# A change to a kernel

A Trainium2 kernel in raw Bass. Each change is traced through the code before it is run; then its result is given, and at the end why.

## The inputs

From the reference program:

~~~python
kernel_name = 'mk_cond_resid_d2_seqx_r8_5a005d'
~~~

The reference program's inputs, by name, type and shape:

~~~text
x: float32 [16, 128, 256]
cond_2048: float32 [16, 256]
L0_cond_W_ih: float32 [256, 768]
L0_cond_W_hh: float32 [256, 768]
L0_cond_b_ih: float32 [768]
L0_cond_b_hh: float32 [768]
L1_cond_ada_w: float32 [256, 1536]
L1_cond_ada_b: float32 [1536]
L1_cond_qkv_w: float32 [256, 6144]
L1_cond_qkv_b: float32 [6144]
L1_cond_out_w: float32 [2048, 256]
L1_cond_out_b: float32 [256]
L1_cond_ffn_w1: float32 [256, 1024]
L1_cond_ffn_b1: float32 [1024]
L1_cond_ffn_w2: float32 [1024, 256]
L1_cond_ffn_b2: float32 [256]
~~~

## The kernel

This version passes the check below. Parts that the changes do not touch are left out, as marked.

~~~python
import concourse.bass as bass
from concourse import mybir
from contextlib import ExitStack
import math
P = 128
B, T, D = 16, 128, 256
KD = D // P
GATES = 3 * D
GM = GATES // P
H, DH = 16, 128
INNER = H * DH
MLP = 4 * D
FM = MLP // P
ADA = 6 * D // P
QUAD = 4
NG = B // QUAD
N = QUAD * T
BS = 8
NBL = T // BS
GB = KD * B
assert BS * B == P
EPS = 1e-6
SCALE = DH ** -0.5
CH = 1536
PIECE = CH // 3
WCOLS = (3 * INNER * KD + H * D + KD * MLP + FM * D)
NC = -(-WCOLS // CH)
assert NC == NBL - 2
LAG = 3
EARLY = 2
BI, BH, BA, BQ = 0, GM, 2 * GM, 2 * GM + ADA
BV = BQ + 2 * H
BO = BQ + 3 * H
B1 = BO + KD
B2 = B1 + FM
NB = B2 + KD
SH1, SC1, G1, SH2, SC2, G2 = (i * KD for i in range(6))
def build(nc, x, cond, W_ih, W_hh, b_ih, b_hh, ada_w, ada_b, qkv_w, qkv_b, out_w, out_b,
          f1_w, f1_b, f2_w, f2_b, out):
    f32, f16 = mybir.dt.float32, mybir.dt.float16
    ALU, ACT, AX = mybir.AluOpType, mybir.ActivationFunctionType, mybir.AxisListType
    ctx = ExitStack()
    with ctx:
        def sb(name, shape, dt=f32, scope=ctx):
            return scope.enter_context(nc.sbuf_tensor(name, shape, dt))
        def sem(name):
            return ctx.enter_context(nc.semaphore(name))
        ident = sb("ident", [P, P])
        ident16 = sb("ident16", [P, P], f16)
# ... lines 50 to 52 left out
        ada = sb("ada", [P, ADA, B])
# ... lines 54 to 62 left out
        adaw = sb("adaw", [P, KD, 6 * D], f32, gru)
# ... lines 64 to 67 left out
        wih_hi = sb("wih_hi", [P, KD, GATES], f16, gru)
        wih_lo = sb("wih_lo", [P, KD, GATES], f16, gru)
# ... lines 70 to 77 left out
        xb_hi = sb("xb_hi", [P, KD, P], f16, gru)
        xb_lo = sb("xb_lo", [P, KD, P], f16, gru)
        grz = [sb(f"grz{i}", [P, 2, BS, 2 * GB], f16, gru) for i in (0, 1)]
# ... lines 81 to 93 left out
        xnb = sb("xnb", [P, D], f32, gru)
        ym = sb("ym", [P, KD, P], f32, gru)
# ... lines 96 to 99 left out
        part = sb("part", [P, 3, QUAD])
# ... lines 101 to 130 left out
        bank = [ctx.enter_context(nc.psum_tensor(f"bank{i}", [P, 512], f32)) for i in range(8)]
        AT_O = KD * 3 * INNER
# ... lines 133 to 138 left out
        def sems(names):
            return [sem(n) for n in names.split()]
# ... lines 141 to 147 left out
        xt_T, xt_32, xt_hi, xt_lo, rz_mm, nb_mm, rz_hi, nb_hi, rz_lo, nb_lo = sems(
            "xt_T xt_32 xt_hi xt_lo rz_mm nb_mm rz_hi nb_hi rz_lo nb_lo")
        xrb_ok, xr_ok, lb_T, lb_nat, lb_st, lb_a, lb_b, lb_c, lb_r, lb_xn, lb_B, lb_m, lb_y, lb_hi, lb_lo = sems(
            "xrb_ok xr_ok lb_T lb_nat lb_st lb_a lb_b lb_c lb_r lb_xn lb_B lb_m lb_y lb_hi lb_lo")
# ... lines 152 to 165 left out
        per_k, half, heads = 3 * INNER // CH, CH // 2, CH // D
# ... lines 167 to 174 left out
        assert len(chunks) == NC
        def cols(at, n):
            return slice(at, at + n) if isinstance(at, int) else bass.ds(at, n)
        @block.sync
        def _(sp):
            for at, src, n in ((BI, b_ih, GM), (BH, b_hh, GM), (BA, ada_b, ADA), (BQ, qkv_b, 3 * H), (BO, out_b, KD),
                               (B1, f1_b, FM), (B2, f2_b, KD)):
                sp.dma_start(brow[at:at + n, :], src.rearrange("(n p) -> n p", p=P)).then_inc(rows_in, 16)
            sp.dma_start(crow[:, :], cond).then_inc(rows_in, 16)
            for n, w in enumerate((W_ih, W_hh)):
                sp.dma_start(wg32[:, n, :, :], w.rearrange("(k p) c -> p k c", p=P)).then_inc(gatew_in, 16)
            def load_x(n):
                for t in range(BS):
                    sp.dma_start(xin[t * B:(t + 1) * B, :], x[:, n * BS + t, :]).then_inc(x_in, 16)
            def load_chunk(c):
                if c >= 2:
                    sp.wait_ge(chunk_lo, 3 * (c - 1))
                for at, src in chunks[c]:
                    n = math.prod(src.shape[1:])
                    dst = stage[:, c % 2, at:at + n]
                    sp.dma_start(dst if len(src.shape) == 2 else dst.rearrange("p (a b) -> p a b", a=src.shape[1]),
                                 src).then_inc(stage_in[c % 2], 16)
            load_x(0)
            sp.dma_start(adaw[:, :, :], ada_w.rearrange("(k p) c -> p k c", p=P)).then_inc(adaw_in, 16)
            for c in (0, 1):
                load_chunk(c)
# ... lines 201 to 215 left out
        def _(pool):
            nc.gpsimd.memset(ident[:, :], 0.0).then_inc(ident0, 1)
            pool.wait_ge(ident0, 1)
            nc.gpsimd.affine_select(out=ident[:, :], in_=ident[:, :], compare_op=ALU.not_equal, fill=1.0, base=0,
                                    pattern=[[-1, P]], channel_multiplier=1).then_inc(ident_ok, 1)
            pool.wait_ge(ident_ok, 1)
            nc.gpsimd.tensor_copy(ident16[:, :], ident[:, :]).then_inc(const_ok, 1)
            nc.gpsimd.memset(nhalf[:, :], -0.5).then_inc(const_ok, 1)
            mul, add, sub = ALU.mult, ALU.add, ALU.subtract
            gtt, gts = nc.gpsimd.tensor_tensor, nc.gpsimd.tensor_scalar
            def x_low(n):
                pool.wait_ge(xt_hi, n + 1)
                pool.wait_ge(xt_32, n + 1)
                gtt(xb_lo[:, :, :], x32[:, n % 2, :, :], xb_hi[:, :, :], sub).then_inc(xt_lo, 1)
            def keep_rows(n):
                pool.wait_ge(xrb_ok, KD * (n + 1))
                nc.gpsimd.tensor_copy(xr[:, :, :, cols(n * BS, BS)].rearrange("p k b t -> p k t b"),
                                      xrb[:, :, :].rearrange("p k (t b) -> p k t b", b=B)).then_inc(xr_ok, 1)
            def row_stats(n):
# ... lines 235 to 243 left out
                pool.wait_ge(lb_b, n + 1)
                gts(lb[:, 4:5], lb[:, 4:5], 0.25, None, mul).then_inc(lb_c, 1)
                pool.wait_ge(lb_c, 2 * n + 1)
                gtt(lb[:, 6:7], lb[:, 4:5], lb[:, 5:6], add).then_inc(lb_c, 1)
                pool.wait_ge(lb_c, 2 * n + 2)
                gtt(lb[:, 7:8], lb[:, 6:7], nhalf[:, 0:1], ALU.pow).then_inc(lb_r, 1)
            def y_low(n):
                pool.wait_ge(lb_hi, n + 1)
                at = cols(n * BS, BS)
                gtt(y_lo[:, :, :, at].rearrange("p k b t -> p k t b"),
                    yb[:, :, :].rearrange("p k (t b) -> p k t b", b=B),
                    y_hi[:, :, :, at].rearrange("p k b t -> p k t b"), sub).then_inc(lb_lo, 1)
            def split_chunk(c):
                for i in range(min(3, (WCOLS - c * CH) // PIECE)):
                    at = slice(c * CH + i * PIECE, c * CH + (i + 1) * PIECE)
                    pool.wait_ge(chunk_hi, 3 * c + i + 1)
                    gtt(w_lo[:, at], stage[:, c % 2, i * PIECE:(i + 1) * PIECE], w_hi[:, at], sub
                        ).then_inc(chunk_lo, 1)
# ... lines 262 to 273 left out
            def norm_in(g):
                pool.wait_ge(o_res, g + 1)
                if not (isinstance(g, int) and g == 0):
                    pool.wait_ge(ln_T, g)
                nc.gpsimd.tensor_copy(tin[:, :, :, :].rearrange("p j k t -> p k j t"),
                                      xr2[:, :, cols(g * QUAD, QUAD), :]).then_inc(ln_in, 1)
            def norm_rstd(g):
                pool.wait_ge(ln_ve, g + 1)
                gtt(rstd[:, :], veps[:, :], nhalf[:, 0:QUAD], ALU.pow).then_inc(ln_rstd, 1)
            def norm_low(g):
                pool.wait_ge(ln_hi, g + 1)
                quad = cols(g * QUAD, QUAD)
                gtt(y_lo[:, :, quad, :].rearrange("p k j t -> p j k t"), yf[:, :, :, :],
                    y_hi[:, :, quad, :].rearrange("p k j t -> p j k t"), sub).then_inc(ln_lo, 1)
            def sum_rest(g):
                quad = cols(g * QUAD, QUAD)
                pool.wait_ge(o_res, g + 1)
                for k in range(KD):
                    gtt(xr[:, k, quad, :], xr[:, k, quad, :],
                        gb2[:, k, quad].unsqueeze(2).broadcast_to([P, QUAD, T]), add).then_inc(rest_a, 1)
                pool.wait_ge(rest_a, g * KD + KD)
                gtt(xr[:, :, quad, :], xr[:, :, quad, :], xr2[:, :, quad, :], add).then_inc(rest_ok, 1)
# ... lines 296 to 304 left out
            sum_rest(NG - 1)
        @block.tensor
        def _(pe):
            def product(ps, w, a, start, stop):
                mm = nc.tensor.matmul
                mm(ps, w[0], a[0], start=start, stop=False, skip_group_check=True)
                mm(ps, w[1], a[0], start=False, stop=False, skip_group_check=True)
                return mm(ps, w[0], a[1], start=False, stop=stop, skip_group_check=True)
            def x_block_T(n):
                pe.wait_ge(x_in, (n + 1) * (16 * BS))
                if not (isinstance(n, int) and n == 0):
                    pe.wait_ge(xt_hi, n)
                    pe.wait_ge(xt_32, n)
                for k in range(KD):
                    mm = nc.tensor.transpose(bank[1][:, k * P:(k + 1) * P], xin[:, k * P:(k + 1) * P], ident[:, :])
                mm.then_inc(xt_T, 1)
            def x_bias(n, rz):
                cut = BS * 2 * GB
                ps, at, last_read = (bank[2], slice(0, cut), rz_lo) if rz else (bank[3], slice(cut, None), nb_lo)
                if not (isinstance(n, int) and n == 0):
                    pe.wait_ge(last_read, 2 * n if rz else n)
                for half, first in ((bx_hi, True), (bx_lo, False)):
                    nc.tensor.matmul(ps[:, 0:cut if rz else cut // 2], ident16[:, :], half[:, at], start=first,
                                     stop=False, skip_group_check=True)
            def x_tile(n, m):
                if m == 4:
                    pe.wait_ge(xt_lo, n + 1)
                ps, i, width = (bank[2], m, 4 * B) if m < 4 else (bank[3], m - 4, 2 * B)
                ps = ps[:, 0:BS * width].rearrange("p (t c) -> p t c", c=width)[:, :, i * B:(i + 1) * B]
                w = slice(m * P, (m + 1) * P)
                for k in range(KD):
                    mm = product(ps, (wih_hi[:, k, w], wih_lo[:, k, w]), (xb_hi[:, k, :], xb_lo[:, k, :]), False,
                                 k == KD - 1)
                if m in (3, 5):
                    mm.then_inc(nb_mm if m == 5 else rz_mm, 1)
            def rows_T(n):
                pe.wait_ge(xrb_ok, (n + 1) * KD)
                for k in range(KD):
                    mm = nc.tensor.transpose(bank[4][:, k * P:(k + 1) * P], xrb[:, k, :], ident[:, :])
                mm.then_inc(lb_T, 1)
            def rows_back(n):
                pe.wait_ge(lb_xn, n + 1)
                for k in range(KD):
                    mm = nc.tensor.transpose(bank[5][:, k * P:(k + 1) * P], xnb[:, k * P:(k + 1) * P], ident[:, :])
                mm.then_inc(lb_B, 1)
            pe.wait_ge(ident_ok, 1)
            pe.wait_ge(rows_in, 16 * 8)
            nc.tensor.transpose(bank[0][:, 0:NB], brow[:, :], ident[0:NB, 0:NB])
            for k in range(KD):
                mm = nc.tensor.transpose(bank[0][:, P + k * B:P + (k + 1) * B], crow[:, k * P:(k + 1) * P],
                                         ident[0:B, 0:B])
            mm.then_inc(small_T, 1)
            x_block_T(0)
            pe.wait_ge(bx_ok, 1)
            pe.wait_ge(const_ok, 1)
            pe.wait_ge(wg_lo, 1)
            x_bias(0, False)
            for m in (4, 5):
                x_tile(0, m)
            x_bias(0, True)
            for m in range(4):
                x_tile(0, m)
            pe.wait_ge(wg_lo, 2)
            def modulation(tiles):
                for m in tiles:
                    for k in range(KD):
                        mm = nc.tensor.matmul(bank[5][:, m * B:(m + 1) * B], adaw[:, k, m * P:(m + 1) * P],
                                              condT[:, k, :], start=(k == 0), stop=(k == KD - 1))
                if tiles[-1] == ADA - 1:
                    mm.then_inc(ada_mm, 1)
            pe.wait_ge(bn_ok, 2)
            rb, hb, zb = bank[0], bank[6], bank[7]
            hb2 = hb[:, 0:2 * GB].rearrange("p (j s) -> p j s", s=2)
            def gru_step(r, par, s):
                t1 = r * BS + (s + 1)
                if s == 0:
                    pe.wait_ge(rz_lo, r * 2 + 1)
                    pe.wait_ge(nb_lo, r + 1)
                if s == BS // 2:
                    pe.wait_ge(rz_lo, r * 2 + 2)
                pe.wait_ge(oz_ok, t1)
                for ps, c in ((rb, 0), (zb, GB)):
                    for i in (0, 1):
                        nc.tensor.matmul(ps[:, 0:GB], ident16[:, :], grz[i][:, par, s, c:c + GB], start=(i == 0),
                                         stop=False, skip_group_check=True)
                pe.wait_ge(npre_ok, t1)
                for i in (0, 1):
                    nc.tensor.matmul(hb[:, 0:2 * GB], ident16[:, :], gnb[i][:, par, s, :, :], start=(i == 0),
                                     stop=False, skip_group_check=True)
                pe.wait_ge(hhi_ok, t1)
                r_sums = (0, lambda m: rb[:, m * B:(m + 1) * B])
                hn_sums = (4, lambda m: hb2[:, m * B:(m + 1) * B, 0])
                z_sums = (2, lambda m: zb[:, m * B:(m + 1) * B])
                def gate(sums, high):
                    m0, out = sums
                    for m in range(2):
                        for k in range(KD):
                            w = slice((m0 + m) * P, (m0 + m + 1) * P)
                            a = h_hi[:, k * B:(k + 1) * B, 1] if high else h_lo[:, k * B:(k + 1) * B]
                            for half in (whh_hi, whh_lo) if high else (whh_hi,):
                                mm = nc.tensor.matmul(out(m), half[:, k, w], a, start=False, stop=not high,
                                                      skip_group_check=True)
                    return mm
                gate(r_sums, True)
                gate(hn_sums, True)
                pe.wait_ge(hlo_ok, t1)
                gate(r_sums, False).then_inc(r_mm, 1)
                gate(hn_sums, False).then_inc(hn_mm, 1)
                gate(z_sums, True)
                gate(z_sums, False).then_inc(z_mm, 1)
            def gru_block(r, par, rows, ahead):
                for s in range(BS):
                    gru_step(r, par, s)
                    if ahead:
                        if s == 0:
                            x_block_T(r + 1)
                        elif s == 1:
                            x_bias(r + 1, False)
                        elif s == 2:
                            x_bias(r + 1, True)
                        elif s == 3:
                            x_tile(r + 1, 4)
                            x_tile(r + 1, 5)
                        elif s == 4:
                            x_tile(r + 1, 0)
                            x_tile(r + 1, 1)
                        elif s == 5:
                            x_tile(r + 1, 2)
                            x_tile(r + 1, 3)
                    if rows and s == 2:
                        rows_T(r - 1)
                    if rows and s == 5:
                        rows_back(r - 1)
                    if not rows and s < 7:
                        pe.wait_ge(adaw_in, 16)
                        modulation({0: (0, 1), 1: (2, 3), 2: (4, 5), 3: (6,), 4: (7,), 5: (8,), 6: (9, 10, 11)}[s])
            gru_block(0, 0, False, True)
            with pe.Fori(1, NBL - 2, 2) as r:
                gru_block(r, 1, True, True)
                gru_block(r + 1, 0, True, True)
            gru_block(NBL - 1, 1, True, False)
            rows_T(NBL - 1)
            rows_back(NBL - 1)
            pe.wait_ge(lb_lo, NBL)
            pe.wait_ge(chunk_lo, WCOLS // PIECE)
            def norm_rows(g, base=6):
                pe.wait_ge(ln_in, g + 1)
                if not (isinstance(g, int) and g == 0):
                    pe.wait_ge(ln_y, g)
                for i in range(QUAD * KD):
                    j, k = i // KD, i % KD
                    at = (j % 2 * KD + k) * P
                    mm = nc.tensor.transpose(bank[base + j // 2][:, at:at + P], tin[:, j, k, :], ident[:, :])
                mm.then_inc(ln_T, 1)
            def norm_back(g, base=6):
                pe.wait_ge(ln_xn, g + 1)
                for i in range(QUAD * KD):
                    j, k = i // KD, i % KD
                    at = (j % 2 * KD + k) * P
                    mm = nc.tensor.transpose(bank[base + j // 2][:, at:at + P], xn[:, j, k * P:(k + 1) * P], ident[:, :])
                mm.then_inc(ln_B, 1)
            def project_out(g, head, first, last):
                pe.wait_ge(a_l, g * H + (head + 1))
                for k in range(KD):
                    w = cols(head * D + k * P, P)
                    mm = product(bank[6 + k][:, :], (wo_hi[:, w], wo_lo[:, w]), (aT_hi[:, :], aT_lo[:, :]),
                                 first, last)
                if last:
                    mm.then_inc(o_mm, 1)
            def step(g, i, u, new=True, old=True, add=None):
                done = g * H + i
                some = not (isinstance(done, int) and done == 0)
                quad = cols(g * QUAD, QUAD)
                y = [(y_hi[:, k, quad, :], y_lo[:, k, quad, :]) for k in range(KD)]
                if old:
                    pe.wait_ge(s_pn, done - 1)
                    for j in range(QUAD):
                        mm = nc.tensor.transpose(bank[4][:, j * T:(j + 1) * T], pn[:, u, j, :], ident[:, :])
                    mm.then_inc(p_T, 1)
                if new:
# ... lines 485 to 525 left out
            def middle(g):
                step(g, LAG, LAG % 2, add=(g, 0, True, False))
                with pe.Fori(LAG + 1, H - 1, 2) as i:
                    for u in (0, 1):
                        step(g, i + u, u, add=(g, i + (u - LAG), False, False))
# ... lines 531 to 542 left out
            def up(g, m):
                first = isinstance(g, int) and g == 0
                quad = cols(g * QUAD, QUAD)
                if m == 0:
                    pe.wait_ge(ln_lo, g + 1)
                if not (first and m < 2):
                    pe.wait_ge(f_gelu, g * FM + (m - 1))
                w = slice(m * P, (m + 1) * P)
                for k in range(KD):
                    mm = product(bank[m % 2][:, :], (w1_hi[:, k, w], w1_lo[:, k, w]),
                                 (y_hi[:, k, quad, :], y_lo[:, k, quad, :]), k == 0, k == KD - 1)
                mm.then_inc(f_up, 1)
            def down(g, m):
                pe.wait_ge(f_lo, g * FM + (m + 1))
                if m == 0 and not (isinstance(g, int) and g == 0):
                    pe.wait_ge(f_out, g * QUAD)
                for k in range(KD):
                    w, a = slice(k * P, (k + 1) * P), m % 2
                    mm = product(bank[4 + k][:, :], (w2_hi[:, m, w], w2_lo[:, m, w]),
                                 (hid_hi[:, a, :], hid_lo[:, a, :]), m == 0, m == FM - 1)
                mm.then_inc(f_down, 1)
            def rows_out(g):
                for j in range(QUAD):
                    pe.wait_ge(f_out, g * QUAD + (j + 1))
                    if j >= 2:
                        pe.wait_ge(y_nat, g * QUAD + (j - 1))
                    for k in range(KD):
                        mm = nc.tensor.transpose(bank[2 + j % 2][:, k * P:(k + 1) * P], yT[:, k, j, :], ident[:, :])
                    mm.then_inc(y_T, 1)
            def tiles_to_end(g, normalise):
                for m in range(EARLY, FM):
                    up(g, m)
                    down(g, m - 1)
                    if normalise and m == EARLY:
                        norm_rows(g + 1)
                    if normalise and m == EARLY + 3:
                        norm_back(g + 1)
            up(0, 0)
            up(0, 1)
            down(0, 0)
            with pe.Fori(0, NG - 1) as g:
# ... lines 584 to 588 left out
                down(g + 1, 0)
            tiles_to_end(NG - 1, False)
            down(NG - 1, FM - 1)
            rows_out(NG - 1)
        @block.scalar
        def _(act):
            copy, ident_f = ACT.Copy, ACT.Identity
            def x_full(n, par):
                act.wait_ge(xt_T, n + 1)
                if not (isinstance(n, int) and n < 2):
                    act.wait_ge(xrb_ok, (n - 1) * KD)
                nc.scalar.activation(x32[:, par, :, :], bank[1][:, 0:D].rearrange("p (k c) -> p k c", k=KD),
                                     copy).then_inc(xt_32, 1)
            def x_high(n):
                act.wait_ge(xt_T, n + 1)
                nc.scalar.activation(xb_hi[:, :, :], bank[1][:, 0:D].rearrange("p (k c) -> p k c", k=KD),
                                     copy).then_inc(xt_hi, 1)
            def rz_high(n, par):
                act.wait_ge(rz_mm, n + 1)
                nc.scalar.activation(grz[0][:, par, :, :], bank[2][:, :].rearrange("p (t c) -> p t c", t=BS), copy
                                     ).then_inc(rz_hi, 1)
            def nb_high(n, par):
                act.wait_ge(nb_mm, n + 1)
                nc.scalar.activation(gnb[0][:, par, :, :, 1], bank[3][:, 0:BS * GB].rearrange("p (t c) -> p t c", t=BS),
                                     copy).then_inc(nb_hi, 1)
            def rows_full(n):
                act.wait_ge(lb_T, n + 1)
                nc.scalar.activation(natb[:, :], bank[4][:, 0:D], copy).then_inc(lb_nat, 1)
            def y_high(n):
                act.wait_ge(lb_y, n + 1)
                for k in range(KD):
                    op = nc.scalar.activation(y_hi[:, k, :, cols(n * BS, BS)].rearrange("p b t -> p t b"),
                                              yb[:, k, :].rearrange("p (t b) -> p t b", b=B), copy)
                op.then_inc(lb_hi, 1)
            def piece_high(r, par, i):
                if i == 0:
                    act.wait_ge(stage_in[1 - par], (r + par) * 16)
                nc.scalar.activation(w_hi[:, cols((r - 1) * CH + i * PIECE, PIECE)],
                                     stage[:, 1 - par, i * PIECE:(i + 1) * PIECE], copy).then_inc(chunk_hi, 1)
            act.wait_ge(npre_ok, 1)
            nc.scalar.activation(zg[:, :], zr[:, :, 0], ACT.Sigmoid).then_inc(oz_ok, 1)
            act.wait_ge(gatew_in, 32)
            nc.scalar.activation(wih_hi[:, :, :], wg32[:, 0, :, :], copy).then_inc(wg_hi, 1)
            x_high(0)
            x_full(0, 0)
            nc.scalar.activation(whh_hi[:, :, :], wg32[:, 1, :, :], copy).then_inc(wg_hi, 1)
            act.wait_ge(bn_ok, 1)
            nb_high(0, 0)
            rz_high(0, 0)
            def gru_block(r, par, rows, ahead):
                for s in range(BS):
                    t1 = r * BS + (s + 1)
                    act.wait_ge(r_mm, t1)
                    nc.scalar.activation(zr[:, :, 1], bank[0][:, 0:GB], ACT.Sigmoid).then_inc(r_ok, 1)
                    act.wait_ge(z_mm, t1)
                    nc.scalar.activation(zg[:, :], bank[7][:, 0:GB], ACT.Sigmoid).then_inc(z_ok, 1)
                    nc.scalar.activation(zz[:, :, 1], bank[7][:, 0:GB], ACT.Sigmoid, scale=-1.0).then_inc(oz_ok, 1)
                    act.wait_ge(npre_ok, t1 + 1)
                    nc.scalar.activation(nu[:, :, 0], npre[:, :, 1], ACT.Tanh).then_inc(n_ok, 1)
                    if ahead:
                        if s == 0:
                            x_high(r + 1)
                        elif s == 1:
                            x_full(r + 1, 1 - par)
                        elif s == 4:
                            nb_high(r + 1, 1 - par)
                        elif s == 5:
                            rz_high(r + 1, 1 - par)
                    if rows and s == 2:
                        rows_full(r - 1)
                    if rows and ahead and s in (3, 4, 6):
                        piece_high(r, par, {3: 0, 4: 1, 6: 2}[s])
                    if rows and s == 7:
                        y_high(r - 1)
            gru_block(0, 0, False, True)
            with act.Fori(1, NBL - 2, 2) as r:
                gru_block(r, 1, True, True)
                gru_block(r + 1, 0, True, True)
            gru_block(NBL - 1, 1, True, False)
            rows_full(NBL - 1)
            y_high(NBL - 1)
            def norm_high(g):
                act.wait_ge(ln_y, g + 1)
                nc.scalar.activation(y_hi[:, :, cols(g * QUAD, QUAD), :].rearrange("p k j t -> p j k t"),
                                     yf[:, :, :, :], copy).then_inc(ln_hi, 1)
            def gate_out(g):
                act.wait_ge(o_mm, g + 1)
                for k in range(KD):
                    for j in range(QUAD):
                        b = g * QUAD + j
                        op = nc.scalar.activation(gated[:, k, j, :], bank[6 + k][:, j * T:(j + 1) * T], ident_f,
                                                  bias=gbo[:, k, cols(b, 1)], scale=ada[:, G1 + k, cols(b, 1)])
                op.then_inc(o_gated, 1)
            def step(g, i, u, new=True, soft=True, old=None, gated_group=None):
                done = g * H + i
                if old is not None:
                    act.wait_ge(p_T, done - 1)
                    nc.scalar.activation(pT_hi[:, :], bank[4][:, :], copy).then_inc(p_h, 1)
                if soft:
                    act.wait_ge(s_nm, done)
                    if not (isinstance(done, int) and done == 1):
                        act.wait_ge(s_pn, done - 1)
                    for j in range(QUAD):
# ... lines 692 to 709 left out
                if new:
                    act.wait_ge(v_mm, done + 1)
                    nc.scalar.activation(v_hi[:, u, :], bank[2][:, :], copy).then_inc(v_h, 1)
            def middle(g):
                step(g, LAG, LAG % 2, old=BV + LAG - 2)
                with act.Fori(LAG + 1, H - 1, 2) as i:
                    for u in (0, 1):
                        step(g, i + u, u, old=i + (BV + u - 2))
# ... lines 718 to 728 left out
            def feed_forward(g, m):
                first = isinstance(g, int) and g == 0
                act.wait_ge(f_up, g * FM + (m + 1))
                if not (first and m < 2):
                    act.wait_ge(f_lo, g * FM + (m - 1))
                nc.scalar.activation(hf[:, m % 2, :], bank[m % 2][:, :], ACT.Gelu,
                                     bias=bT[:, B1 + m:B1 + m + 1]).then_inc(f_gelu, 1)
                act.wait_ge(f_gelu, g * FM + (m + 1))
                if not (first and m < 2):
                    act.wait_ge(f_down, g * FM + (m - 1))
                nc.scalar.activation(hid_hi[:, m % 2, :], hf[:, m % 2, :], copy).then_inc(f_hi, 1)
            def rows_out(g):
                for j in range(QUAD):
                    act.wait_ge(y_T, g * QUAD + (j + 1))
                    nc.scalar.activation(ynat[:, cols(g * QUAD + j, 1), :],
                                         bank[2 + j % 2][:, 0:D].unsqueeze(1), copy).then_inc(y_nat, 1)
            for m in range(EARLY):
                feed_forward(0, m)
# ... lines 747 to 758 left out
        def _(dve):
            tt, ts, stt = nc.vector.tensor_tensor, nc.vector.tensor_scalar, nc.vector.scalar_tensor_tensor
            copy = nc.vector.tensor_copy
            nc.vector.memset(zr[:, :, :], 0.0)
            nc.vector.memset(zz[:, :, :], 0.0)
            nc.vector.memset(npre[:, :, :], 0.0).then_inc(npre_ok, 1)
            dve.wait_ge(npre_ok, 1)
            dve.wait_ge(small_T, 1)
            copy(bT[:, :], bank[0][:, 0:NB]).then_inc(small_sb, 1)
            copy(condT[:, :, :], bank[0][:, P:P + GB].rearrange("p (k b) -> p k b", k=KD)).then_inc(cond_ok, 1)
            dve.wait_ge(small_sb, 1)
            tt(bx[:, 0:4], bT[:, BI:BI + 4], bT[:, BH:BH + 4], ALU.add).then_inc(bx_a, 1)
            copy(bx[:, 4:6], bT[:, BI + 4:BI + 6]).then_inc(bx_a, 1)
            copy(bn32[:, :, :, :, :].rearrange("p r t k b -> p (r t) k b"),
                 bT[:, BH + 4:BH + 6].unsqueeze(1).unsqueeze(3).broadcast_to([P, 2 * BS, KD, B])).then_inc(bn_a, 1)
            dve.wait_ge(bx_a, 2)
            rz = BS * 2 * GB
            for at, n_tiles, m0 in ((0, 4, 0), (rz, 2, 4)):
                copy(bx32[:, at:at + BS * n_tiles * B].rearrange("p (t m b) -> p t m b", t=BS, m=n_tiles),
                     bx[:, m0:m0 + n_tiles].unsqueeze(1).unsqueeze(3).broadcast_to([P, BS, n_tiles, B])
                     ).then_inc(bx_b, 1)
            dve.wait_ge(bn_a, 1)
            bn = bn32[:, :, :, :, :].rearrange("p r t k b -> p (r t k b)")
            nb = [g[:, :, :, :, 0].rearrange("p r t j -> p (r t j)") for g in gnb]
            copy(nb[0], bn).then_inc(bn_ok, 1)
            dve.wait_ge(bx_b, 2)
            copy(bx_hi[:, :], bx32[:, :]).then_inc(bx_c, 1)
            dve.wait_ge(bn_ok, 1)
            tt(nb[1], bn, nb[0], ALU.subtract).then_inc(bn_ok, 1)
            dve.wait_ge(bx_c, 1)
            tt(bx_lo[:, :], bx32[:, :], bx_hi[:, :], ALU.subtract).then_inc(bx_ok, 1)
            dve.wait_ge(cond_ok, 1)
            cond_row = condT[:, :, :].rearrange("p k b -> p (k b)")
            copy(hs[:, 1, BS - 1, :, 1], cond_row).then_inc(zeros_ok, 1)
            copy(h_hi[:, :, 1], cond_row).then_inc(hhi_ok, 1)
            dve.wait_ge(hhi_ok, 1)
            tt(h_lo[:, :], cond_row, h_hi[:, :, 1], ALU.subtract).then_inc(hlo_ok, 1)
            for n, (hi, lo) in enumerate(((wih_hi, wih_lo), (whh_hi, whh_lo))):
                dve.wait_ge(wg_hi, n + 1)
                tt(lo[:, :, :], wg32[:, n, :, :], hi[:, :, :], ALU.subtract).then_inc(wg_lo, 1)
            def modulation():
                dve.wait_ge(ada_mm, 1)
                tt(ada[:, :, :], bank[5][:, 0:ADA * B].rearrange("p (m b) -> p m b", b=B),
                   bT[:, BA:BA + ADA].unsqueeze(2).broadcast_to([P, ADA, B]), ALU.add).then_inc(ada_add, 1)
                dve.wait_ge(ada_add, 1)
                for sc in (SC1, SC2):
                    nc.vector.tensor_scalar_add(ada[:, sc:sc + KD, :], ada[:, sc:sc + KD, :], 1.0).then_inc(ada_ok, 1)
                for dst, gate_tile, bias in ((gbo, G1, BO), (gb2, G2, B2)):
                    tt(dst[:, :, :], ada[:, gate_tile:gate_tile + KD, :],
                       bT[:, bias:bias + KD].unsqueeze(2).broadcast_to([P, KD, B]), ALU.mult).then_inc(ada_ok, 1)
            def rz_low(n, par, half):
                t, c = slice(half * BS // 2, (half + 1) * BS // 2), BS * GB
                if half == 0:
                    dve.wait_ge(rz_hi, n + 1)
                tt(grz[1][:, par, t, :], bank[2][:, half * c:(half + 1) * c].rearrange("p (t c) -> p t c", t=BS // 2),
                   grz[0][:, par, t, :], ALU.subtract).then_inc(rz_lo, 1)
            def nb_low(n, par):
                dve.wait_ge(nb_hi, n + 1)
                tt(gnb[1][:, par, :, :, 1], bank[3][:, 0:BS * GB].rearrange("p (t c) -> p t c", t=BS),
                   gnb[0][:, par, :, :, 1], ALU.subtract).then_inc(nb_lo, 1)
            def rows_sum(n, par, k):
                if k == 0:
                    dve.wait_ge(h32_ok, (n + 1) * BS)
                    if not (isinstance(n, int) and n == 0):
                        dve.wait_ge(xr_ok, n)
                tt(xrb[:, k, :].rearrange("p (t b) -> p t b", b=B),
                   x32[:, par, k, :].rearrange("p (t b) -> p t b", b=B),
                   hs[:, par, :, k * B:(k + 1) * B, 1], ALU.add).then_inc(xrb_ok, 1)
            def rows_stats(n):
                dve.wait_ge(lb_nat, n + 1)
                nc.vector.bn_stats(stb[:, :], natb[:, :]).then_inc(lb_st, 1)
            def rows_norm(n):
                dve.wait_ge(lb_r, n + 1)
                ts(xnb[:, :], natb[:, :], lb[:, 3:4], lb[:, 7:8], ALU.subtract, ALU.mult).then_inc(lb_xn, 1)
            def modulate(dst, src, tile, op, done, n):
                tt(dst[:, :, :].rearrange("p k (t b) -> p k t b", b=B), src.rearrange("p (k t b) -> p k t b", k=KD, b=B),
                   ada[:, tile:tile + KD, :].unsqueeze(2).broadcast_to([P, KD, BS, B]), op).then_inc(done, 1)
            def rows_scale(n):
                dve.wait_ge(lb_B, n + 1)
                dve.wait_ge(ada_ok, 4)
                modulate(ym, bank[5][:, 0:D], SC1, ALU.mult, lb_m, n)
            def rows_shift(n):
                dve.wait_ge(lb_m, n + 1)
                if not (isinstance(n, int) and n == 0):
                    dve.wait_ge(lb_lo, n)
                modulate(yb, ym[:, :, :].rearrange("p k c -> p (k c)"), SH1, ALU.add, lb_y, n)
            nb_low(0, 0)
            for half in (0, 1):
                rz_low(0, 0, half)
            def gru_block(r, par, rows, ahead):
                for s in range(BS):
                    t1 = r * BS + (s + 1)
                    dve.wait_ge(r_ok, t1)
                    dve.wait_ge(hn_mm, t1)
                    nc.vector.tensor_tensor_scan(npre[:, :, :].rearrange("p j s -> p (j s)"),
                                                 zr[:, :, :].rearrange("p j s -> p (j s)"), bank[6][:, 0:2 * GB], 0.0,
                                                 ALU.mult, ALU.add).then_inc(npre_ok, 1)
                    dve.wait_ge(z_ok, t1)
                    before = hs[:, 1 - par, BS - 1, :, 1] if s == 0 else hs[:, par, s - 1, :, 1]
                    tt(nu[:, :, 1], zg[:, :], before, ALU.mult).then_inc(u_ok, 1)
                    dve.wait_ge(u_ok, t1)
                    dve.wait_ge(n_ok, t1)
                    gates = (zz[:, :, :].rearrange("p j s -> p (j s)"), nu[:, :, :].rearrange("p j s -> p (j s)"),
                             0.0, ALU.mult, ALU.add)
                    nc.vector.tensor_tensor_scan(h_hi[:, :, :].rearrange("p j s -> p (j s)"), *gates
                                                 ).then_inc(hhi_ok, 1)
                    nc.vector.tensor_tensor_scan(hs[:, par, s, :, :].rearrange("p j s -> p (j s)"), *gates
                                                 ).then_inc(h32_ok, 1)
                    dve.wait_ge(h32_ok, t1)
                    tt(h_lo[:, :], hs[:, par, s, :, 1], h_hi[:, :, 1], ALU.subtract).then_inc(hlo_ok, 1)
                    if s == 1 and not (isinstance(r, int) and r == 0):
                        rz_low(r, par, 1)
                    if rows:
                        if s == 0:
                            for k in range(KD):
                                rows_sum(r - 1, 1 - par, k)
                        elif s in rows_stage:
                            rows_stage[s](r - 1)
                    elif s == BS - 1:
                        modulation()
                    if ahead and s == 4:
                        nb_low(r + 1, 1 - par)
                    if ahead and s == 6:
                        rz_low(r + 1, 1 - par, 0)
            rows_stage = {2: rows_stats, 4: rows_norm, 5: rows_scale, 6: rows_shift}
            gru_block(0, 0, False, True)
            with dve.Fori(1, NBL - 2, 2) as r:
                gru_block(r, 1, True, True)
                gru_block(r + 1, 0, True, True)
            gru_block(NBL - 1, 1, True, False)
            for k in range(KD):
                rows_sum(NBL - 1, 1, k)
            for s in rows_stage:
                rows_stage[s](NBL - 1)
            def norm_stats(g, base=6):
                dve.wait_ge(ln_T, g + 1)
                for j in range(QUAD):
                    at = j % 2 * D
                    nc.vector.bn_stats(st6[:, j, :], bank[base + j // 2][:, at:at + D]).then_inc(ln_st, 1)
                dve.wait_ge(ln_st, g * QUAD + QUAD)
                even_mean, even_m2, odd_mean, odd_m2 = (st6[:, :, i] for i in (1, 2, 4, 5))
                tt(part[:, 0, :], even_mean, odd_mean, ALU.add).then_inc(ln_ag, 1)
                tt(part[:, 1, :], even_mean, odd_mean, ALU.subtract).then_inc(ln_ag, 1)
                tt(part[:, 2, :], even_m2, odd_m2, ALU.add).then_inc(ln_ag, 1)
                dve.wait_ge(ln_ag, g * 6 + 3)
                ts(mean[:, :], part[:, 0, :], 0.5, None, ALU.mult).then_inc(ln_ag, 1)
                stt(msq[:, :], part[:, 1, :], 0.25, part[:, 1, :], ALU.mult, ALU.mult).then_inc(ln_ag, 1)
                ts(mvar[:, :], part[:, 2, :], 1.0 / D, EPS, ALU.mult, ALU.add).then_inc(ln_ag, 1)
                dve.wait_ge(ln_ag, g * 6 + 6)
                tt(veps[:, :], msq[:, :], mvar[:, :], ALU.add).then_inc(ln_ve, 1)
            def norm_scale(g, base=6):
                dve.wait_ge(ln_rstd, g + 1)
                for j in range(QUAD):
                    at = j % 2 * D
                    op = ts(xn[:, j, :], bank[base + j // 2][:, at:at + D], mean[:, j:j + 1], rstd[:, j:j + 1],
                            ALU.subtract, ALU.mult)
                op.then_inc(ln_xn, 1)
            def norm_modulate(g, base=6):
                dve.wait_ge(ln_B, g + 1)
                if not (isinstance(g, int) and g == 0):
                    dve.wait_ge(ln_lo, g)
                for i in range(QUAD * KD):
                    j, k = i // KD, i % KD
                    at, b = (j % 2 * KD + k) * P, cols(g * QUAD + j, 1)
                    op = ts(yf[:, j, k, :], bank[base + j // 2][:, at:at + P], ada[:, SC2 + k, b], ada[:, SH2 + k, b],
                            ALU.mult, ALU.add)
                op.then_inc(ln_y, 1)
            def step(g, i, u, new=True, soft=True, old=None):
                done = g * H + i
                if soft:
# ... lines 929 to 933 left out
                    dve.wait_ge(v_h, done)
                    tt(v_lo[:, 1 - u, :], bank[2][:, :], v_hi[:, 1 - u, :], ALU.subtract).then_inc(v_l, 1)
                if old is not None:
                    dve.wait_ge(p_h, done - 1)
                    tt(pT_lo[:, :], bank[4][:, :], pT_hi[:, :], ALU.subtract).then_inc(p_l, 1)
                if soft:
                    dve.wait_ge(s_exp, done)
                    nc.vector.reciprocal(rden[:, :], den[:, :]).then_inc(s_rd, 1)
                    dve.wait_ge(s_rd, done)
                    tt(pn[:, 1 - u, :, :], prob[:, :, :], rden[:, :].unsqueeze(2).broadcast_to([P, QUAD, T]),
                       ALU.mult).then_inc(s_pn, 1)
                if new:
                    dve.wait_ge(q_h, done + 1)
# ... lines 947 to 955 left out
            def middle(g):
                step(g, LAG, LAG % 2, old=BV + LAG - 2)
                with dve.Fori(LAG + 1, H - 1, 2) as i:
                    for u in (0, 1):
                        step(g, i + u, u, old=i + (BV + u - 2))
            def residual(g):
                quad = cols(g * QUAD, QUAD)
                dve.wait_ge(o_gated, g + 1)
                for k in range(KD):
                    op = tt(xr2[:, k, quad, :], gated[:, k, :, :], xr[:, k, quad, :], ALU.add)
                op.then_inc(o_res, 1)
# ... lines 967 to 980 left out
            def feed_forward(g, m):
                dve.wait_ge(f_hi, g * FM + (m + 1))
                tt(hid_lo[:, m % 2, :], hf[:, m % 2, :], hid_hi[:, m % 2, :], ALU.subtract).then_inc(f_lo, 1)
            def sum_group(g):
                dve.wait_ge(f_down, g * FM + FM)
                dve.wait_ge(rest_ok, g + 1)
                for j in range(QUAD):
                    b = cols(g * QUAD + j, 1)
                    for k in range(KD):
                        op = stt(yT[:, k, j, :], bank[4 + k][:, j * T:(j + 1) * T], ada[:, G2 + k, b],
                                 xr[:, k, b, :].rearrange("p b t -> p (b t)"), ALU.mult, ALU.add)
                    op.then_inc(f_out, 1)
# ... lines 993 to 1009 left out
_INS = ["x", "cond_2048", "L0_cond_W_ih", "L0_cond_W_hh", "L0_cond_b_ih", "L0_cond_b_hh", "L1_cond_ada_w",
        "L1_cond_ada_b", "L1_cond_qkv_w", "L1_cond_qkv_b", "L1_cond_out_w", "L1_cond_out_b", "L1_cond_ffn_w1",
        "L1_cond_ffn_b1", "L1_cond_ffn_w2", "L1_cond_ffn_b2"]
def kernel(**inputs):
# ... lines 1014 to 1018 left out
    for name in _INS:
        a = _np.ascontiguousarray(inputs[name])
        arrays[f"in_{name}"] = a
        args.append(nc.dram_tensor(f"in_{name}", a.shape, mybir.dt.from_np(a.dtype), kind="ExternalInput").ap())
    args.append(nc.dram_tensor("out", (B, T, D), mybir.dt.float32, kind="ExternalOutput").ap())
# ... lines 1024 to 1027 left out
~~~

## The check

Each version is built for the chip and then run in the instruction-level simulator with its race detector on. The run must end, and the outputs must be finite and agree with the reference within bounds. A version can fail by a data race, a semaphore race, a deadlock, NaN or inf, wrong values, a read of memory that it has not written, or a refusal by the build. The simulator fills memory that was never written with NaN and refuses most reads of bytes that still belong to an earlier tile.

## Change 1, to the kernel above

~~~diff
--- before.py
+++ after.py
@@ -318,25 +318,28 @@
                 for k in range(KD):
                     mm = nc.tensor.transpose(bank[1][:, k * P:(k + 1) * P], xin[:, k * P:(k + 1) * P], ident[:, :])
                 mm.then_inc(xt_T, 1)
-            def x_bias(n, rz):
-                cut = BS * 2 * GB
-                ps, at, last_read = (bank[2], slice(0, cut), rz_lo) if rz else (bank[3], slice(cut, None), nb_lo)
+            def x_bias(n, part):
+                c = BS * GB
+                ps, at = ((bank[2], slice(0, c)), (bank[5], slice(c, 2 * c)), (bank[3], slice(2 * c, 3 * c)))[part]
                 if not (isinstance(n, int) and n == 0):
-                    pe.wait_ge(last_read, 2 * n if rz else n)
+                    pe.wait_ge(*((rz_lo, 2 * n - 1 + part) if part < 2 else (nb_lo, n)))
                 for half, first in ((bx_hi, True), (bx_lo, False)):
-                    nc.tensor.matmul(ps[:, 0:cut if rz else cut // 2], ident16[:, :], half[:, at], start=first,
-                                     stop=False, skip_group_check=True)
-            def x_tile(n, m):
-                if m == 4:
+                    nc.tensor.matmul(ps[:, 0:c], ident16[:, :], half[:, at], start=first, stop=False,
+                                     skip_group_check=True)
+            def x_part(n, m, half):
+                if (m, half) == (4, 0):
                     pe.wait_ge(xt_lo, n + 1)
-                ps, i, width = (bank[2], m, 4 * B) if m < 4 else (bank[3], m - 4, 2 * B)
-                ps = ps[:, 0:BS * width].rearrange("p (t c) -> p t c", c=width)[:, :, i * B:(i + 1) * B]
-                w = slice(m * P, (m + 1) * P)
+                ps, i, width, t0 = ((bank[2], bank[5])[half], m, 4 * B, 0) if m < 4 else (bank[3], m - 4, 2 * B,
+                                                                                          half * BS // 2)
+                ps = ps[:, 0:BS * GB].rearrange("p (t c) -> p t c", c=width)[:, t0:t0 + BS // 2, i * B:(i + 1) * B]
+                w, a = slice(m * P, (m + 1) * P), slice(half * P // 2, (half + 1) * P // 2)
                 for k in range(KD):
-                    mm = product(ps, (wih_hi[:, k, w], wih_lo[:, k, w]), (xb_hi[:, k, :], xb_lo[:, k, :]), False,
+                    mm = product(ps, (wih_hi[:, k, w], wih_lo[:, k, w]), (xb_hi[:, k, a], xb_lo[:, k, a]), False,
                                  k == KD - 1)
-                if m in (3, 5):
-                    mm.then_inc(nb_mm if m == 5 else rz_mm, 1)
+                if m == 3:
+                    mm.then_inc(rz_mm, 1)
+                if (m, half) == (5, 1):
+                    mm.then_inc(nb_mm, 1)
             def rows_T(n):
                 pe.wait_ge(xrb_ok, (n + 1) * KD)
                 for k in range(KD):
@@ -345,7 +348,7 @@
             def rows_back(n):
                 pe.wait_ge(lb_xn, n + 1)
                 for k in range(KD):
-                    mm = nc.tensor.transpose(bank[5][:, k * P:(k + 1) * P], xnb[:, k * P:(k + 1) * P], ident[:, :])
+                    mm = nc.tensor.transpose(bank[4][:, k * P:(k + 1) * P], xnb[:, k * P:(k + 1) * P], ident[:, :])
                 mm.then_inc(lb_B, 1)
             pe.wait_ge(ident_ok, 1)
             pe.wait_ge(rows_in, 16 * 8)
@@ -358,17 +361,19 @@
             pe.wait_ge(bx_ok, 1)
             pe.wait_ge(const_ok, 1)
             pe.wait_ge(wg_lo, 1)
-            x_bias(0, False)
-            for m in (4, 5):
-                x_tile(0, m)
-            x_bias(0, True)
-            for m in range(4):
-                x_tile(0, m)
+            x_bias(0, 2)
+            for half in (0, 1):
+                for m in (4, 5):
+                    x_part(0, m, half)
+            for half in (0, 1):
+                x_bias(0, half)
+                for m in range(4):
+                    x_part(0, m, half)
             pe.wait_ge(wg_lo, 2)
             def modulation(tiles):
                 for m in tiles:
                     for k in range(KD):
-                        mm = nc.tensor.matmul(bank[5][:, m * B:(m + 1) * B], adaw[:, k, m * P:(m + 1) * P],
+                        mm = nc.tensor.matmul(bank[4][:, m * B:(m + 1) * B], adaw[:, k, m * P:(m + 1) * P],
                                               condT[:, k, :], start=(k == 0), stop=(k == KD - 1))
                 if tiles[-1] == ADA - 1:
                     mm.then_inc(ada_mm, 1)
@@ -418,26 +423,19 @@
                     if ahead:
                         if s == 0:
                             x_block_T(r + 1)
-                        elif s == 1:
-                            x_bias(r + 1, False)
-                        elif s == 2:
-                            x_bias(r + 1, True)
-                        elif s == 3:
-                            x_tile(r + 1, 4)
-                            x_tile(r + 1, 5)
-                        elif s == 4:
-                            x_tile(r + 1, 0)
-                            x_tile(r + 1, 1)
-                        elif s == 5:
-                            x_tile(r + 1, 2)
-                            x_tile(r + 1, 3)
-                    if rows and s == 2:
+                        elif s in (1, 2, 5):
+                            x_bias(r + 1, {1: 2, 2: 0, 5: 1}[s])
+                        for m, half in parts.get(s, ()):
+                            x_part(r + 1, m, half)
+                    if rows and s == 1:
                         rows_T(r - 1)
                     if rows and s == 5:
                         rows_back(r - 1)
                     if not rows and s < 7:
                         pe.wait_ge(adaw_in, 16)
                         modulation({0: (0, 1), 1: (2, 3), 2: (4, 5), 3: (6,), 4: (7,), 5: (8,), 6: (9, 10, 11)}[s])
+            parts = {3: ((4, 0), (5, 0), (4, 1)), 4: ((5, 1), (0, 0), (1, 0)), 5: ((2, 0), (3, 0)),
+                     6: ((0, 1), (1, 1), (2, 1)), 7: ((3, 1),)}
             gru_block(0, 0, False, True)
             with pe.Fori(1, NBL - 2, 2) as r:
                 gru_block(r, 1, True, True)
@@ -603,9 +601,11 @@
                 act.wait_ge(xt_T, n + 1)
                 nc.scalar.activation(xb_hi[:, :, :], bank[1][:, 0:D].rearrange("p (k c) -> p k c", k=KD),
                                      copy).then_inc(xt_hi, 1)
-            def rz_high(n, par):
-                act.wait_ge(rz_mm, n + 1)
-                nc.scalar.activation(grz[0][:, par, :, :], bank[2][:, :].rearrange("p (t c) -> p t c", t=BS), copy
+            def rz_high(n, par, half):
+                t, c = slice(half * BS // 2, (half + 1) * BS // 2), BS * GB
+                act.wait_ge(rz_mm, n * 2 + (half + 1))
+                nc.scalar.activation(grz[0][:, par, t, :],
+                                     bank[(2, 5)[half]][:, 0:c].rearrange("p (t c) -> p t c", t=BS // 2), copy
                                      ).then_inc(rz_hi, 1)
             def nb_high(n, par):
                 act.wait_ge(nb_mm, n + 1)
@@ -634,7 +634,8 @@
             nc.scalar.activation(whh_hi[:, :, :], wg32[:, 1, :, :], copy).then_inc(wg_hi, 1)
             act.wait_ge(bn_ok, 1)
             nb_high(0, 0)
-            rz_high(0, 0)
+            for half in (0, 1):
+                rz_high(0, 0, half)
             def gru_block(r, par, rows, ahead):
                 for s in range(BS):
                     t1 = r * BS + (s + 1)
@@ -652,8 +653,8 @@
                             x_full(r + 1, 1 - par)
                         elif s == 4:
                             nb_high(r + 1, 1 - par)
-                        elif s == 5:
-                            rz_high(r + 1, 1 - par)
+                        elif s in (5, 7):
+                            rz_high(r + 1, 1 - par, s // 7)
                     if rows and s == 2:
                         rows_full(r - 1)
                     if rows and ahead and s in (3, 4, 6):
@@ -798,7 +799,7 @@
                 tt(lo[:, :, :], wg32[:, n, :, :], hi[:, :, :], ALU.subtract).then_inc(wg_lo, 1)
             def modulation():
                 dve.wait_ge(ada_mm, 1)
-                tt(ada[:, :, :], bank[5][:, 0:ADA * B].rearrange("p (m b) -> p m b", b=B),
+                tt(ada[:, :, :], bank[4][:, 0:ADA * B].rearrange("p (m b) -> p m b", b=B),
                    bT[:, BA:BA + ADA].unsqueeze(2).broadcast_to([P, ADA, B]), ALU.add).then_inc(ada_add, 1)
                 dve.wait_ge(ada_add, 1)
                 for sc in (SC1, SC2):
@@ -808,9 +809,8 @@
                        bT[:, bias:bias + KD].unsqueeze(2).broadcast_to([P, KD, B]), ALU.mult).then_inc(ada_ok, 1)
             def rz_low(n, par, half):
                 t, c = slice(half * BS // 2, (half + 1) * BS // 2), BS * GB
-                if half == 0:
-                    dve.wait_ge(rz_hi, n + 1)
-                tt(grz[1][:, par, t, :], bank[2][:, half * c:(half + 1) * c].rearrange("p (t c) -> p t c", t=BS // 2),
+                dve.wait_ge(rz_hi, n * 2 + (half + 1))
+                tt(grz[1][:, par, t, :], bank[(2, 5)[half]][:, 0:c].rearrange("p (t c) -> p t c", t=BS // 2),
                    grz[0][:, par, t, :], ALU.subtract).then_inc(rz_lo, 1)
             def nb_low(n, par):
                 dve.wait_ge(nb_hi, n + 1)
@@ -836,7 +836,7 @@
             def rows_scale(n):
                 dve.wait_ge(lb_B, n + 1)
                 dve.wait_ge(ada_ok, 4)
-                modulate(ym, bank[5][:, 0:D], SC1, ALU.mult, lb_m, n)
+                modulate(ym, bank[4][:, 0:D], SC1, ALU.mult, lb_m, n)
             def rows_shift(n):
                 dve.wait_ge(lb_m, n + 1)
                 if not (isinstance(n, int) and n == 0):
@@ -876,7 +876,7 @@
                             rows_stage[s](r - 1)
                     elif s == BS - 1:
                         modulation()
-                    if ahead and s == 4:
+                    if ahead and s == 5:
                         nb_low(r + 1, 1 - par)
                     if ahead and s == 6:
                         rz_low(r + 1, 1 - par, 0)
~~~

### Trace

1. The hunks in order.
 - PE `x_bias(n, part)` fills 256 columns (c = BS*GB) of bank 2, 5 or 3 and waits on `rz_lo` or `nb_lo`.
 - `x_part(n, m, half)` replaces `x_tile`; it writes four time steps, and `rz_mm` now rises twice per block.
 - `rows_back` moves from bank 5 to bank 4.
 - The PE prologue issues the halves in turn, and the modulation products move to bank 4.
 - PE `gru_block` gets the table `parts`, and `rows_T` moves from s=2 to s=1.
 - ACT `rz_high` takes a half, in the prologue and at s=5 and s=7.
 - DVE `modulation` and `rows_scale` read bank 4; `rz_low` waits `rz_hi` at both halves; `nb_low` moves from s=4 to s=5.

2. Do the shapes and columns match? BS=8, GB=32, so c=256. `bx32` holds 8 steps of 64 columns for r/z (0:512), then 8 of 32 for n (512:768). The slices 0:256, 256:512 and 512:768 are therefore steps 0-3, steps 4-7 and the n tiles. In `x_part`, for m<4, 256 columns at c=64 give t=4, and `t0`=0 takes all of them. For m≥4, c=32 gives t=8 and `t0` is 0 or 4. The moving slice is 0:64 or 64:128; `load_x` stores rows at `t * B`, so column 64 is step 4. Output [P,4,16] matches 64 moving columns. `rz_high` and `rz_low` view 0:256 as t=4, c=64 against `grz[..][:, par, t, :]`, also 4 by 64. All agree.

3. Is every tile produced once and after its bias? Bank 3 gets its bias at s=1, then (4,0), (5,0), (4,1) at s=3 and (5,1) at s=4. Bank 2 gets its bias at s=2, then (0,0), (1,0) at s=4 and (2,0), (3,0) at s=5. Bank 5 gets its bias at s=5, and (0,1), (1,1), (2,1) follow at s=6, (3,1) at s=7. Only the first bias matmul has `start`; it clears the bits of one bank, and the Trainium skill's PSUM page gives the zero region as that bank over the written quadrants. No other group is open there meanwhile, so the later products add.

4. Do the counts of `rz_mm`, `rz_hi` and `rz_lo` fit? `rz_mm` is raised by (3,0) and (3,1): for n=0 to 1 and 2, for n=1 to 3 and 4, for n=15 to 31 and 32. `rz_high` waits `n * 2 + (half + 1)`, the same numbers; `s // 7` gives 0 at s=5 and 1 at s=7. `rz_hi` then goes the same way, and `rz_low` waits the same values. `rz_lo` reaches 2n+1 and 2n+2. `gru_step` waits `r * 2 + 1` at s=0 and `r * 2 + 2` at s=4. Block 0 skips the s=1 `rz_low`, since the DVE prologue did both halves. In block 15 the s=1 call waits `rz_hi` 32, raised by ACT in block 14 at s=7. The counts close.

5. Can a bias overwrite sums still being read? Part 0 of n waits `rz_lo` 2n-1: for n=1, 1; for n=8, 15; exactly half 0 of n-1. Part 1 waits 2n, which is half 1 of n-1, raised by DVE at s=1 of the same block for n≥2, before PE needs it at s=5. Each `rz_low` waits for its `rz_hi`, so ACT's read is finished too. Part 2 waits `nb_lo` n, raised at s=5 of the preceding block, and `nb_low` waits for `nb_hi`. These waits order every reader of banks 2, 3 and 5 before the next PE write.

6. Bank 4 now carries three uses. Can `rows_T` at s=1 overwrite the modulation sums or the bank that `rows_scale` reads? In block 1, `rows_T(0)` waits `xrb_ok` 2, raised by `rows_sum` on DVE at s=0 of block 1. DVE `modulation` ran at s=7 of block 0 and stopped at `dve.wait_ge(ada_add, 1)`, so its bank read had finished. For a middle block r=8, `rows_T(7)` waits `xrb_ok` 16; DVE raised that after `rows_shift(6)`, which waited `lb_m`, the completion of `rows_scale(6)`. Bank 4 is free in both cases.

7. Can `rows_back` overwrite bank 4 while `rows_full` reads it? `rows_back(n)` waits `lb_xn`. `rows_norm` raises it after `lb_r`, and `rows_norm` itself reads `natb`, which `rows_stats` had waited for through `lb_nat`, raised by the very ACT copy of bank 4. `rows_stats` precedes `rows_norm` on DVE, so the copy has completed. After block 15, `rows_T(15)` waits `xrb_ok` 32, behind `rows_scale(14)`; then `pe.wait_ge(lb_lo, NBL)` precedes the attention use of bank 4.

8. `xb_hi` and `xb_lo` are now read until s=7. Is the next write ordered? ACT `x_high(r+2)` waits `xt_T` r+3, raised by `x_block_T(r+2)`, which PE issues at s=0 of the next block after (3,1). The TensorE page states that matmuls start and complete in program order, so those reads are over. `x_low` waits `xt_hi`, hence is later still.

9. `grz[0][:, 1-par, 4:8]` is rewritten by ACT at s=7 of block r. Its readers were PE steps of block r-1, and ACT has waited `r_mm` of block r. `grz[1]` half 1 is written by DVE at s=1 of block r, while its readers were in block r-2.

10. Does a cycle of waits arise? PE at s=1 needs `rows_sum` from DVE s=0, which needs `xr_ok` of the block before. ACT at s=7 needs (3,1), which PE issues with no wait after step 7. DVE at s=1 then needs that ACT result, after its own step 1; PE reaches `rz_lo` 2r+2 only at s=4. ACT at s=4 needs (5,1) at PE s=4; DVE `nb_low` at s=5 needs that. Nothing points backwards. The Pool order in lines 262-273 and the body of `row_stats` are left out; the printed waits give Pool no new dependence except `lb_hi` slightly later.

11. Names: `parts` is bound before the first `gru_block` call, and `part` shadows the SBUF tensor only inside `x_bias`. The loop `for half in (0, 1)` makes `half` local in the PE and ACT functions, but the printed uses there are their own parameters or loop names. Lines left out could read the outer one, which cannot be judged.

12. Weighing: no fault was found. The riskiest new access is `rows_T` at s=1 writing bank 4 after `rows_scale`; `xrb_ok`, raised on DVE after `lb_m` was waited for, closes it. The forecast is a pass, with the remainder on lines not printed.

Verdict before the run: it passes the check (chance of passing: 90 in 100).

### Result

The version passed the check.

## Why change 1 passed

A near version failed with a data race:

~~~text
PsumBankConflict: PSUM bank conflict (core 0): Activation READ(bank2) and the earlier PE WRITE(bank2) both use PSUM bank 2, partitions 0-31, and nothing orders them: the earlier instruction is PE instruction #81 and engine Activation is only synchronized with PE instructions through #57.
Prior Instruction I-885 :  PE Matmult out=[dt.float32@bank2_set+304:[[512, 128], [64, 4], [1, 16]]] in=[dt.float16@xb_lo_set+192:[[256, 128], [1, 64]], dt.float16@wih_hi_set+1152:[[1536, 128], [1, 128]]] start_tensor_calc=False stop_tensor_calc=True tile_size=(128, 128) tile_position=(0, 0)  update:S[rz_mm]++1
[cut]
~~~

From that version to this one (the hunks that bear on the fault; 4 others are left out):

~~~diff
--- before.py
+++ after.py
@@ -319,18 +319,18 @@
                     mm = nc.tensor.transpose(bank[1][:, k * P:(k + 1) * P], xin[:, k * P:(k + 1) * P], ident[:, :])
                 mm.then_inc(xt_T, 1)
-            def x_bias(n, rz):
-                cut = BS * 2 * GB
-                ps, at, last_read = (bank[2], slice(0, cut), rz_lo) if rz else (bank[3], slice(cut, None), nb_lo)
+            def x_bias(n, part):
+                c = BS * GB
+                ps, at = ((bank[2], slice(0, c)), (bank[5], slice(c, 2 * c)), (bank[3], slice(2 * c, 3 * c)))[part]
                 if not (isinstance(n, int) and n == 0):
-                    pe.wait_ge(last_read, 2 * n if rz else n)
+                    pe.wait_ge(*((rz_lo, 2 * n - 1 + part) if part < 2 else (nb_lo, n)))
                 for half, first in ((bx_hi, True), (bx_lo, False)):
-                    nc.tensor.matmul(ps[:, 0:cut if rz else cut // 2], ident16[:, :], half[:, at], start=first,
-                                     stop=False, skip_group_check=True)
+                    nc.tensor.matmul(ps[:, 0:c], ident16[:, :], half[:, at], start=first, stop=False,
+                                     skip_group_check=True)
             def x_part(n, m, half):
                 if (m, half) == (4, 0):
                     pe.wait_ge(xt_lo, n + 1)
-                ps, i, width = (bank[2], m, 4 * B) if m < 4 else (bank[3], m - 4, 2 * B)
-                t = slice(half * BS // 2, (half + 1) * BS // 2)
-                ps = ps[:, 0:BS * width].rearrange("p (t c) -> p t c", c=width)[:, t, i * B:(i + 1) * B]
+                ps, i, width, t0 = ((bank[2], bank[5])[half], m, 4 * B, 0) if m < 4 else (bank[3], m - 4, 2 * B,
+                                                                                          half * BS // 2)
+                ps = ps[:, 0:BS * GB].rearrange("p (t c) -> p t c", c=width)[:, t0:t0 + BS // 2, i * B:(i + 1) * B]
                 w, a = slice(m * P, (m + 1) * P), slice(half * P // 2, (half + 1) * P // 2)
                 for k in range(KD):
@@ -362,10 +362,10 @@
             pe.wait_ge(const_ok, 1)
             pe.wait_ge(wg_lo, 1)
-            x_bias(0, False)
+            x_bias(0, 2)
             for half in (0, 1):
                 for m in (4, 5):
                     x_part(0, m, half)
-            x_bias(0, True)
             for half in (0, 1):
+                x_bias(0, half)
                 for m in range(4):
                     x_part(0, m, half)
@@ -424,8 +424,6 @@
                         if s == 0:
                             x_block_T(r + 1)
-                        elif s == 1:
-                            x_bias(r + 1, False)
-                        elif s == 2:
-                            x_bias(r + 1, True)
+                        elif s in (1, 2, 5):
+                            x_bias(r + 1, {1: 2, 2: 0, 5: 1}[s])
                         for m, half in parts.get(s, ()):
                             x_part(r + 1, m, half)
@@ -608,5 +606,5 @@
                 act.wait_ge(rz_mm, n * 2 + (half + 1))
                 nc.scalar.activation(grz[0][:, par, t, :],
-                                     bank[2][:, half * c:(half + 1) * c].rearrange("p (t c) -> p t c", t=BS // 2), copy
+                                     bank[(2, 5)[half]][:, 0:c].rearrange("p (t c) -> p t c", t=BS // 2), copy
                                      ).then_inc(rz_hi, 1)
             def nb_high(n, par):
@@ -813,5 +811,5 @@
                 t, c = slice(half * BS // 2, (half + 1) * BS // 2), BS * GB
                 dve.wait_ge(rz_hi, n * 2 + (half + 1))
-                tt(grz[1][:, par, t, :], bank[2][:, half * c:(half + 1) * c].rearrange("p (t c) -> p t c", t=BS // 2),
+                tt(grz[1][:, par, t, :], bank[(2, 5)[half]][:, 0:c].rearrange("p (t c) -> p t c", t=BS // 2),
                    grz[0][:, par, t, :], ALU.subtract).then_inc(rz_lo, 1)
             def nb_low(n, par):
~~~

The place most easily broken is the early read of half the r/z sums. `rz_mm` now rises at each `m == 3`, so ACT reads steps 0-3 while PE still computes steps 4-7. What keeps this right is `ps, i, width, t0 = ((bank[2], bank[5])[half], m, 4 * B, 0) if m < 4`: the second half goes to another bank, and `rz_high` and `rz_low` follow with `bank[(2, 5)[half]]`. Bank 2 is next written under `rz_lo` at 2n-1, after both readers.

The near version kept both halves in bank 2. Its message fits the prologue: 5 transposes, 2 bias matmuls, 24 products for bank 3, 2 bias matmuls and 24 products end at #57, which is (3, 0); 24 more end at #81, which is (3, 1). Offset 304 is 256 + 48, `xb_lo_set+192` is k=1 with half 1, and 1152 is 768 + 384, so m=3. ACT had waited only for #57.

The deciding rule comes from the message and the PSUM page: two engines on one bank and quadrant need an order, even at disjoint columns. In the original kernel `rz_mm` rose once, after all tiles.

On a chip. No chip run of this version is shown, and a pass in the simulator leaves that open.

The trace in hindsight. The forecast was right. Steps 3 and 5 carry it: each half has its own bank, and `rz_lo` 2n-1 or 2n (1 for n=1, 15 for n=8, part 0) orders its reuse. The trace never asked outright whether ACT reads one half while PE writes the other, the fault of the near version; step 12 ranked `rows_T` on bank 4 as riskiest instead. Step 6 closes that one soundly: `xrb_ok` 2 and 16 recount.

Step 9 is incomplete: it names only PE steps as readers of `grz[0]`, while DVE's `rz_low` reads it too; PE waits for that `rz_lo` at s=4 of block r-1, so the order holds. Step 10 (Pool order, `row_stats`) and step 11 (outer `half`) rested on left-out lines; the pass settles both doubts for the simulator only.

To carry over. When a completion signal is split so that a reader starts on part of a PSUM result, check that the writer's remaining parts go to a different bank or quadrant, or wait for that reader, because disjoint columns of one bank and quadrant still conflict; then check the wait before each bank is reused.
